# A change to a kernel

A Trainium2 kernel in raw Bass. Each change is traced through the code before it is run; then its result is given, and at the end why.

## The inputs

The reference program's inputs, by name, type and shape:

~~~text
x: float32 [8, 256, 128]
ctx_1024: float32 [8, 1601, 128]
itok_BxSx64_0_2047: int32 [8, 256, 64]
L0_xattn_Wq: float32 [128, 128]
L0_xattn_bq: float32 [128]
L0_xattn_Wkv: float32 [128, 256]
L0_xattn_bkv: float32 [256]
L0_xattn_Wo: float32 [128, 128]
L0_xattn_bo: float32 [128]
L0_ffn_w1: float32 [8, 352, 128]
L0_ffn_w2: float32 [8, 128, 352]
L0_ffn_w3: float32 [8, 352, 128]
L0_ffn_new_w1: float32 [1, 352, 128]
L0_ffn_new_w2: float32 [1, 128, 352]
L0_ffn_new_w3: float32 [1, 352, 128]
L0_ffn_gate_weight: float32 [8, 128]
L0_ffn_new_gate_weight: float32 [1, 128]
L0_ffn_gate_bias: float32 [1]
L1_xattn_W_q: float32 [128, 128]
L1_xattn_W_kv_down: float32 [128, 128]
L1_xattn_W_kv_up: float32 [256, 128]
L1_xattn_W_out: float32 [128, 128]
L1_ffn_gate_w: float32 [8, 128]
L1_ffn_w_gate: float32 [8, 128, 176]
L1_ffn_w_up: float32 [8, 128, 176]
L1_ffn_w_down: float32 [8, 176, 128]
L1_ffn_sw_gate: float32 [128, 176]
L1_ffn_sw_up: float32 [128, 176]
L1_ffn_sw_down: float32 [176, 128]
L1_ffn_shared_gate_w: float32 [1, 128]
~~~

## The kernel

This version passes the check below. Parts that the changes do not touch are left out, as marked.

~~~python
import numpy as np
import concourse.bass as bass
from concourse import mybir
from contextlib import ExitStack
P = 128
NB, NQ, D = 8, 256, 128
NS = NQ // P
NK = 1601
NK1 = 256
NIDX = 64
H, HD = 16, 8
NP = H // 2
SLOT = 64
KC = (NK + P - 1) // P
# ... lines 15 to 23 left out
EPS = 1e-5
NE = 9
# ... lines 26 to 37 stand in the diff
TWO_ONES = float(np.array([1.0, 1.0], np.float32).view(np.uint16)[1::2].copy().view(np.float32)[0])
# ... lines 39 to 45 stand in the diff
          Wq1, Wd1, Wu1, Wout1, gw1, wg, wu, wd, swg, swu, swd, sgw, out):
# ... lines 47 to 52 stand in the diff
            return es.enter_context(nc.sbuf_tensor(name, shape, dt))
        def psum(name, width):
            return es.enter_context(nc.psum_tensor(name, [P, width], f32))
        wq_sb, wkv_sb, wo_sb = sb("wq_sb", [P, D]), sb("wkv_sb", [P, 2 * D]), sb("wo_sb", [P, D])
        wq1T, wd1T, wu1T, wo1T = sb("wq1T", [P, D]), sb("wd1T", [P, D]), sb("wu1T", [P, 2 * D]), sb("wo1T", [P, D])
        bqs = sb("bqs", [P, D])
        bo_bc = sb("bo_bc", [P, D])
# ... lines 60 to 67 stand in the diff
        comb = sb("comb", [P, 2 * V1])
        xs = [sb(f"x{k}", [P, NS, D]) for k in range(3)]
        xn = sb("xn", [P, NS, D])
        xnT = [sb("xnT0", [P, NQ]), sb("xnT1", [P, NQ])]
# ... lines 72 to 88 left out
        w2_nat = kst[:, :, :].rearrange("p a k -> p (a k)").bitcast(f32)[:, 0:F0]
# ... lines 90 to 102 left out
        hid = sb("hid", [P, NHID, NQ])
        iota_i = hid[:, 0, 0:P].bitcast(i32)
        gT_nat = [hid[0:NE, 1 + k, 0:P] for k in range(2)]
        oT = sb("oT", [P, NQ])
# ... lines 107 to 116 left out
        maskT, maskq = sb("maskT", [P, KC1, NQ], bf16), sb("maskq", [P, NS, NK1], bf16)
        lz, le, ls = sb("lz", [P, NS, NE]), sb("le", [P, NS, NE]), sb("ls", [P, NS, NE])
        lneg, lsum, lrec = sb("lneg", [P, NS]), sb("lsum", [P, NS]), sb("lrec", [P, NS])
        top, topi, topf = sb("top", [P, NS, 8]), sb("topi", [P, NS, 8], u32), sb("topf", [P, NS, 2])
# ... lines 121 to 128 stand in the diff
        ctx_in_s, x_in, idx_in, k1st_in = (sem(n) for n in ("ctx_in", "x_in", "idx_in", "k1st_in"))
# ... lines 130 to 136 stand in the diff
        qres_ready, qst_ready, qres1_ready, qst1_ready = (sem(n) for n in ("qres_ready", "qst_ready", "qres1_ready", "qst1_ready"))
# ... lines 138 to 144 stand in the diff
            sem(n) for n in ("w_in", "w2_in", "w3_in", "stage_psum", "stage_dve", "stage_act", "const_ready", "pre_dve", "kst_one", "pre_bv", "pre_psum", "pre_bo"))
        class Steps:
# ... lines 147 to 157 left out
        w1b = [(w1T, w1_nat), (w3T, w3_nat)]
        stages = []
        for dst, nat in w1b:
            for c in range(0, NC0, 4):
# ... lines 162 to 174 stand in the diff
        for k in range(2):
            stages.append((gT[k][:, :], [gT_nat[k][:, :]]))
        PARTS = NS * NM
        NH0 = NP * PARTS
        NG = (KC + 1) // 2
        NGB = NP * NG
        O_AT, C_AT = 1, 2
# ... lines 182 to 216 stand in the diff
            at = []
            def put(t, kind, b, n=0):
                at.append((t, len(at), kind, b, n))
# ... lines 220 to 227 left out
            for b in range(NB):
                own, prep, chain = R * b, R * (b - 1), R * (b + 1)
# ... lines 230 to 254 left out
                for n in range(NCNT):
                    put(own + 2 * AT["dfs"] * n + AT["eq"], "eq", b, n)
                    put(own + 2 * AT["dfs"] * n + AT["cnt"], "cnt", b, n)
                put(own + AT["kk1"], "key", b, 4)
# ... lines 259 to 269 stand in the diff
                    put(chain + AT["all1"] + 0.7 * n, "all1", b, n)
                step = AT["pair"] if b < NB - 1 else AT["pairl"]
                for p in range(NP):
                    for kind in ("pair1", "q1", "s1", "mu", "w1", "c1"):
# ... lines 274 to 289 stand in the diff
            kind, b, n = ev
            if kind in F_NEED:
                fill[ev] = nfill
                nfill += F_NEED[kind]
            if kind in M_NEED:
                slot[ev] = nslot
                nslot += 1
# ... lines 297 to 302 stand in the diff
        at = {ev: k for k, ev in enumerate(EV)}
        given = {ev: at["hd", ev[1], ev[2]] if ev[0] == "gu" else at[ev] for ev in EV}
        last = [None] * NBANK
        f_free, u_free = {}, {}
        for ev in EV:
# ... lines 308 to 325 left out
        count = {ev: n for ev, (group, n) in serial.items()}
# ... lines 327 to 329 left out
        def _(sp):
# ... lines 331 to 341 left out
            sp.dma_start(w2_nat[:, 0:8 * I0].rearrange("p (e i) -> p e i", i=I0), w2.rearrange("e d i -> d e i")).then_inc(w_in, 16)
            sp.dma_start(w2_nat[:, 8 * I0:F0], nw2[0]).then_inc(w_in, 16)
# ... lines 344 to 351 left out
            sp.dma_start(bk_col[:, :], bkv[0:D].rearrange("(p a) -> p a", a=1)).then_inc(w2_in, 16)
            sp.dma_start(bv_col[:, :], bkv[D:2 * D].rearrange("(p a) -> p a", a=1)).then_inc(w2_in, 16)
            sp.dma_start(bo_bc[:, :], bo.partition_broadcast(P)).then_inc(w2_in, 16)
            sp.dma_start(bqs[:, :], bq.partition_broadcast(P)).then_inc(w2_in, 16)
            sp.dma_start(gb_bc[:, 8:9], gb.partition_broadcast(P)).then_inc(w2_in, 16)
            sp.dma_start(wq_sb[:, :], Wq).then_inc(w2_in, 16)
            sp.dma_start(wo_sb[:, :], Wo).then_inc(w2_in, 16)
# ... lines 359 to 378 stand in the diff
                    sp.dma_start(xs[b % 3][:, :, :], x[b:b + 1].rearrange("a (s p) d -> p (a s) d", p=P)).then_inc(x_in, 16)
                    if b >= 1:
                        sp.wait_ge(idxf_ready, b)
                    sp.dma_start(idx_i[:, :, :], itok[b:b + 1].rearrange("a (s p) k -> p (a s) k", p=P)).then_inc(idx_in, 16)
                elif kind == "ldc":
                    if b >= 1:
                        sp.wait_ge(f_psum, fill["ctx", b - 1, 3] + 1)
# ... lines 386 to 388 left out
                elif kind == "key":
                    nkey += 1
                    c0, w = (MMAX * n, min(MMAX, NK - n * MMAX)) if n < 4 else (0, NK1)
# ... lines 392 to 397 left out
                    for t in range(3):
                        dst = k_parts[b % 2, t] if n < 4 else k1_parts[t]
                        sp.dma_start(dst[:, c0:c0 + w], kpart[t][:, 0:w]).then_inc(kw_done, 16)
                    if n == 4:
                        sp.wait_ge(kw_done, 48 * nkey)
                        if b >= 1:
                            sp.wait_ge(f_psum, fill["s1", b - 1, NP - 1] + 1)
# ... lines 405 to 411 left out
                elif kind == "rel":
                    if n == 0:
                        sp.wait_ge(kw_done, 48 * count["key", b, 3])
                        if b == 0:
                            sp.wait_ge(kst_one, 2)
                    if b >= 1:
                        sp.wait_ge(f_psum, fill["s0", b - 1, NG * (2 * n + 2) - 1] + 1)
                    for term in range(NT):
                        src = k_parts[b % 2, KPART[term]].rearrange("(a h d) k -> h d a k", h=2, d=HD)
# ... lines 421 to 428 stand in the diff
        def _(pe):
            def keep_clock(n, bank=quarter[1]):
                for _ in range(n):
# ... lines 432 to 462 left out
            def free_bank(ev):
                if f_free[ev] > 0:
                    pe.wait_ge(f_read, f_free[ev])
                if u_free[ev] > 0:
                    pe.wait_ge(u_read, u_free[ev])
                return quarter[place[ev][0]]
# ... lines 469 to 482 left out
            def scores(b, g):
                p, j = divmod(g, NG)
                if j == 0:
                    pe.wait_ge(u_read, rel["q0", b, p] + 1)
# ... lines 487 to 490 left out
                for c in chunks(j):
                    kn = rows(c, NK)
                    for hh in range(2):
                        o = SLOT * hh
                        m = pe.matmul(own[hh][0:kn, (c % 2) * NQ:(c % 2 + 1) * NQ], kst[o:o + SLOT, p, c * P:c * P + kn],
                                      qp[o:o + SLOT, p % 2, :], start=True, stop=True)
                m.then_inc(f_psum, 1)
            def weigh(b, g):
                p, j = divmod(g, NG)
# ... lines 500 to 505 stand in the diff
                        q = QD * (2 * hh + c % 2)
                        m = pe.matmul(ob[q:q + V1, 0:NQ], vaug[b % 2][0:kn, c, 2 * p + hh, :],
                                      probs[0:kn, (2 * (NGB * b + g) + hh) % NPS, (c % 2) * NQ:(c % 2 + 1) * NQ],
                                      start=(j == 0), stop=(c + 2 >= KC), skip_group_check=True, tile_position=(0, q))
                m.then_inc(pv_done, 1)
            def max_pair(b, p):
                free_bank(("pair1", b, p))
                own = [quarter[q] for q in place["pair1", b, p]]
                if p == 0:
                    pe.wait_ge(k1st_in, 16 * 2 * NT * (b + 1))
                    pe.wait_ge(u_read, rel["mq", b, 0] + 1)
                pe.wait_ge(f_read, fill["all1", b, p // 4] + 1)
# ... lines 518 to 525 left out
            def scores1(b, p):
                pe.wait_ge(u_read, rel["q1", b, p] + 1)
# ... lines 528 to 535 left out
            def weigh1(b, p):
                bank = free_bank(("w1", b, p))
                pe.wait_ge(mulp, NP * b + p + 1)
                for c in range(KC1):
                    for hh in range(2):
                        q = QD * (2 * hh + c)
                        v = c * H * V1 + (2 * p + hh) * V1
                        m = pe.matmul(bank[q:q + QD, 0:NQ], v1_all[:, v:v + QD], probs1[:, (2 * p + hh) % 4, c * NQ:(c + 1) * NQ],
# ... lines 544 to 572 stand in the diff
                if g >= 4:
                    pe.wait_ge((stage_dve, stage_act)[g % 2], (g - 4) // 2 + 1)
# ... lines 575 to 580 left out
            for k in range(2):
                pe.wait_ge((stage_dve, stage_act)[k], (len(stages) + 1 - k) // 2)
            pe.wait_ge(w2_in, 16 * 8)
            pe.wait_ge(pre_bv, 1)
            pe.matmul(quarter[1][:, 0:D], xn[:, 0, :], wo_sb[:, :], start=True, stop=True).then_inc(pre_psum, 1)
            pe.wait_ge(pre_bo, 1)
            for ev in EV:
# ... lines 588 to 591 left out
                    scores(b, n)
                elif kind == "w0":
# ... lines 594 to 601 stand in the diff
                    context_T(free_bank(ev), n).then_inc(f_psum, 1)
                elif kind == "key" and n < 4:
                    bank = free_bank(ev)
                    pe.wait_ge(f_read, fill["ctx", b, n] + 1)
                    w = min(MMAX, NK - n * MMAX)
                    pe.matmul(bank[:, 0:w], wkv_sb[:, 0:D], ctxT[:, n * MMAX:n * MMAX + w], start=True, stop=True).then_inc(f_psum, 1)
                elif kind == "key":
                    bank = free_bank(ev)
                    pe.wait_ge(f_read, fill["lat", b, 0] + 1)
                    pe.matmul(bank[:, 0:NK1], wu1T[:, 0:D], cT[:, :], start=True, stop=True).then_inc(f_psum, 1)
                elif kind == "val":
                    bank = free_bank(ev)
                    pe.wait_ge(f_read, fill["ctx", b, n] + 1)
# ... lines 615 to 638 left out
                elif kind == "cnt":
                    cnt = free_bank(ev)[:, 0:QW * NS * KC1].rearrange("p (q n) -> p q n", n=NS * KC1)
# ... lines 641 to 712 left out
        def _(act):
            def copy(o, i):
                return act.activation(o, i, ACT.Copy)
            for g, (dst, srcs) in enumerate(stages):
                if g % 2 == 1:
                    act.wait_ge(stage_psum, g + 1)
                    np_, w = dst.shape
                    copy(dst, quarter[g % 4][0:np_, 0:w]).then_inc(stage_act, 1)
            act.wait_ge(stage_psum, len(stages))
            act.wait_ge(w2_in, 16 * 8)
            act.wait_ge(pre_dve, 11)
            for ev in EV:
# ... lines 725 to 729 left out
                if kind == "s0":
# ... lines 731 to 735 left out
                    own_banks = um[:, :].rearrange("p (h k) -> p h k", k=512)[0:kn, place[ev][0]:place[ev][-1] + 1, 0:w]
# ... lines 737 to 751 stand in the diff
                    copy(ctxT[:, n * MMAX:n * MMAX + w], bank[:, 0:w]).then_inc(f_read, 1)
                elif kind == "key":
                    c = count[ev]
# ... lines 755 to 792 left out
        def _(dve):
# ... lines 794 to 842 left out
            def queries0(bank, b, st):
# ... lines 844 to 847 left out
                dve.scalar_tensor_tensor(out=qs[:, :, :, :].rearrange("p s h d -> p s (h d)"),
                                         in0=bank[:, 0:NQ].rearrange("p (s n) -> p s n", s=NS), scalar=SCALE,
                                         in1=bqs[:, :].unsqueeze(1).to_broadcast([P, NS, D]), op0=ALU.mult, op1=ALU.add).then_inc(u_read, 1)
                dve.wait_ge(u_read, rel["pq0", b, 0] + 1)
                st.wait()
                high_parts(qst, st).then_inc(qres_ready, 1)
            def gate_scores1(bank, st):
# ... lines 855 to 857 left out
                dve.tensor_tensor(lz[:, :, 0:8], g[:, :, 0:8], lneg[:, :].unsqueeze(2).to_broadcast([P, NS, 8]), ALU.add).then_inc(u_read, 1)
            st = Steps(dve, dve_step)
            dve.memset(gb_bc[:, 0:8], 0.0).then_inc(pre_dve, 1)
            for k in range(2):
                dve.memset(vaug[k][:, :, :, HD:V1], 1.0).then_inc(pre_dve, 1)
            dve.memset(v1_all[:, :], 1.0).then_inc(pre_dve, 1)
            dve.memset(qst[:, :, :, :], 0.0).then_inc(pre_dve, 1)
# ... lines 865 to 873 stand in the diff
                    np_, w = dst.shape
                    dve.tensor_copy(dst, quarter[g % 4][0:np_, 0:w]).then_inc(stage_dve, 1)
            dve.wait_ge(stage_psum, len(stages))
# ... lines 877 to 882 left out
            dve.tensor_tensor(bo_bc[:, :], quarter[1][:, 0:D], bo_bc[:, :], ALU.add).then_inc(pre_bo, 1)
            dve.wait_ge(pre_dve, 11)
            st.wait()
            for ev in EV:
                kind, b, n = ev
                X = xs[b % 3]
                if kind in M_NEED:
                    bank = quarter[place[ev][0]]
                    pair = um[:, :].rearrange("p (h k) -> p h k", k=512)[:, place[ev][0]:place[ev][-1] + 1, :]
                    dve.wait_ge(m_psum, slot[ev] + 1)
                if kind == "part":
# ... lines 894 to 901 left out
                    if n % PARTS == PARTS - 1:
                        dve.wait_ge(u_read, rel[ev] + 1)
                        if own >= 2:
                            dve.wait_ge(m_ready, own - 1)
# ... lines 906 to 925 stand in the diff
                    dve.tensor_copy(qp[:, n % 2, :], bank.bitcast(bf16)[:, 0:NQ]).then_inc(u_read, 1)
                elif kind == "q1":
                    if NP * b + n >= 2:
                        dve.wait_ge(f_psum, fill["s1", b - (n < 2), (n - 2) % NP] + 1)
                    dve.tensor_copy(qp1[:, n % 2, :], bank.bitcast(bf16)[:, 0:NQ]).then_inc(u_read, 1)
                elif kind in ("c0", "c1"):
                    r = (raw, raw1)[kind == "c1"]
                    if n == 0 and b >= 1:
                        dve.wait_ge((at_ready, at1_ready)[kind == "c1"], b)
# ... lines 935 to 943 left out
                elif kind == "n4":
                    dve.wait_ge(x_in, 16 * (b + 1))
                    norm_stats(X, st)
                elif kind in ("n1", "n3"):
# ... lines 948 to 954 stand in the diff
                elif kind == "xT4":
                    if b >= 1:
                        dve.wait_ge(idxc_ready, b)
                    dve.tensor_copy(idx_t[:, :], bank[:, NQ:NQ + P]).then_inc(idxt_ready, 1)
                    dve.tensor_copy(xqT[:, :], bank[:, 0:NQ]).then_inc(u_read, 1)
                elif kind == "pq0":
                    queries0(bank, b, st)
                elif kind == "nm0":
                    dve.wait_ge(u_read, rel["c0", b, NP - 1] + 1)
                    normalise(raw, att, rec, st).then_inc(at_ready, 1)
                elif kind == "nm1":
                    dve.wait_ge(u_read, rel["c1", b, NP - 1] + 1)
                    normalise(raw1, att1, rec1, st).then_inc(at1_ready, 1)
                elif kind in ("aT0", "aT1"):
                    dve.tensor_copy(attT[:, :], bank[:, 0:NQ]).then_inc(u_read, 1)
                elif kind in ("o0", "o1"):
                    if kind == "o0":
                        dve.wait_ge(xb_ready, b + 1)
                    dve.tensor_tensor(X[:, :, :], bank[:, 0:NQ].rearrange("p (s d) -> p s d", s=NS), X[:, :, :], ALU.add).then_inc(u_read, 1)
                elif kind in ("xT1", "xT2"):
                    dve.tensor_copy(xnT[0][:, :], bank[:, 0:NQ]).then_inc(u_read, 1)
                elif kind == "xT3":
                    dve.tensor_copy(xnT[1][:, :], bank[:, 0:NQ]).then_inc(u_read, 1)
                elif kind == "gate0":
                    g = bank[:, 0:NS * NE].rearrange("p (s e) -> p s e", s=NS)
                    dve.tensor_tensor(ls[:, :, :], g, gb_bc[:, :].unsqueeze(1).to_broadcast([P, NS, NE]), ALU.add).then_inc(u_read, 1)
                    dve.wait_ge(u_read, rel[ev] + 1)
                    dve.tensor_scalar(lz[:, :, :], ls[:, :, :], -1.0, None, ALU.mult).then_inc(lz_ready, 1)
                elif kind == "gate1":
                    gate_scores1(bank, st)
# ... lines 985 to 992 stand in the diff
                elif kind == "mq":
                    dve.tensor_copy(maskq[:, :, :].rearrange("p s k -> p (s k)"), bank.bitcast(bf16)[:, 0:NS * NK1]).then_inc(u_read, 1)
                elif kind == "pq1":
                    st.do(dve.memset(qst1[:, :, :, KROWS:SLOT], 0.0))
                    dve.tensor_scalar(qs[:, :, :, :], bank[:, 0:NQ].rearrange("p (s h d) -> p s h d", s=NS, h=H), SCALE, None,
                                      ALU.mult).then_inc(u_read, 1)
                    dve.wait_ge(u_read, rel[ev] + 1)
                    st.wait()
                    high_parts(qst1, st).then_inc(qres1_ready, 1)
                elif kind == "mu":
                    k = (2 * n) % 4
                    dve.wait_ge(f_read, fill["s1", b, n] + 1)
                    dve.scalar_tensor_tensor(out=probs1[:, k:k + 2, :], in0=probs1[:, k:k + 2, :], scalar=BIG,
                                             in1=cntT[b % 2].rearrange("p c q -> p (c q)").unsqueeze(1).to_broadcast([P, 2, 512]),
                                             op0=ALU.min, op1=ALU.mult).then_inc(mulp, 1)
# ... lines 1008 to 1011 left out
        def _(pool):
# ... lines 1013 to 1059 left out
            pool.wait_ge(pre_dve, 11)
            pool.wait_ge(stage_psum, len(stages))
            for ev in EV:
                kind, b, n = ev
                X = xs[b % 3]
                if kind == "part" and n % PARTS == PARTS - 1:
# ... lines 1066 to 1071 stand in the diff
                        prev = NCNT * b + own - 2
                        pool.wait_ge(m_psum, slot["cnt", prev // NCNT, prev % NCNT] + 1)
# ... lines 1074 to 1082 left out
                elif kind == "xT4":
                    if b == 0:
                        pool.wait_ge(pre_bo, 1)
                    pool.wait_ge(ln_ready, norm_no("n4", b))
                    pool.tensor_tensor(X[:, :, :], X[:, :, :], bo_bc[:, :].unsqueeze(1).to_broadcast([P, NS, D]), ALU.add).then_inc(xb_ready, 1)
# ... lines 1088 to 1113 left out
def kernel(**inputs):
# ... lines 1115 to 1119 left out
    for name in _INS:
        a = _np.ascontiguousarray(inputs[name])
        arrays[f"in_{name}"] = a
        args.append(nc.dram_tensor(f"in_{name}", a.shape, mybir.dt.from_np(a.dtype), kind="ExternalInput").ap())
    args.append(nc.dram_tensor("out_0", (NB, NQ, D), mybir.dt.float32, kind="ExternalOutput").ap())
# ... lines 1125 to 1127 left out
~~~

## The check

Each version is built for the chip and then run in the instruction-level simulator with its race detector on. The run must end, and the outputs must be finite and agree with the reference within bounds. A version can fail by a data race, a semaphore race, a deadlock, NaN or inf, wrong values, a read of memory that it has not written, or a refusal by the build. The simulator fills memory that was never written with NaN and refuses most reads of bytes that still belong to an earlier tile.

## Change 1, to the kernel above

~~~diff
--- before.py
+++ after.py
@@ -26,12 +26,11 @@
 I0, I1 = 352, 176
 F0, F1 = NE * I0, NE * I1
 NC0 = (F0 + P - 1) // P
-J0 = 3
-TAIL = I1 - P
-NT1 = (NE + 1) // 2
+NC1 = (F1 + P - 1) // P
 NEG, BIG = -1e30, 3e38
 NPS = 6
-NHID = 8
+NHID = 6
+NCW = 5
 NBANK = 7
 QW, QG = 8, 4
 QD = 32
@@ -39,7 +38,7 @@
 NM = 4
 KM = (NK + NM - 1) // NM
 MMAX = 512
-AT = {'cl': 0.75, 'cl1': 0.75, 'y1': -0.803, 'y0': 0.0, 'turn': 2.997, 'early': 32, 'first': 8, 'side': 1, 'p0': -0.922, 'p0s': 1.05, 'pf': -2.88, 'pfs': 0.697, 'px': 0.0, 'pxs': 1.201, 'psn': 0.1, 'ldx': 2.094, 'ldc': 2, 'ctx': 4.4, 'ctxs': 3, 'key': 20.43, 'keys': 6, 'val': 2.2, 'vals': 1.96, 'rel': 47.968, 'rel3': 1.46, 'n4': 35.113, 'n4a': 36.446, 'xT4': 40.132, 'pq0': 45.745, 'idx': 52.742, 'lat': 14.821, 'all0': 50.579, 'all0s': 0.854, 'q00': -0.128, 'q0': -4.134, 'w0': 2.3, 'ev0': 1.4, 'c0': 2.45, 'dfs': 1.5, 'df': 0.6, 'eq': 4.381, 'cnt': 5.6, 'kk1': 48.096, 'kv1': 48.342, 'nm0': 2.7, 'aT0': 3.214, 'o0': 4.1, 'n1': 4.281, 'n1a': 5.081, 'xT1': 6.1, 'gate0': 7.0, 'le0': 8.1, 'rt0': 8.969, 'msk': 9.063, 'mq': 12.923, 'hd': 0.663, 'dn0': 2.2, 'dn1': 2.2, 'n2': 0.003, 'n2a': 1.906, 'xT2': 2.248, 'pq1': 2.606, 'all1': 5.709, 'pair0': 8.718, 'pair': 4.232, 'pairl': 1.495, 'pair1': -0.133, 'q1': 2.167, 's1': 3.149, 'mu': 3.717, 'w1': 5.642, 'c1': 7.454, 'nm1': 47.4, 'aT1': 48.3, 'o1': 48.455, 'n3': 49.3, 'n3a': 50.245, 'xT3': 51.385, 'gate1': 52.3, 'le1': 53.2, 'rt1': 55.07}
+AT = {'cl': 0.75, 'cl1': 0.75, 'y1': -0.803, 'y0': 0.0, 'turn': 2.997, 'early': 32, 'first': 8, 'side': 1, 'p0': -0.922, 'p0s': 1.05, 'pf': -2.88, 'pfs': 0.697, 'px': 0.0, 'pxs': 1.201, 'psn': 0.1, 'ldx': 2.094, 'ldc': 2, 'ctx': 4.4, 'ctxs': 3, 'key': 20.43, 'keys': 6, 'val': 2.2, 'vals': 1.96, 'rel': 47.968, 'rel3': 1.46, 'n4': 35.113, 'n4a': 36.446, 'xT4': 40.132, 'pq0': 45.745, 'idx': 52.742, 'lat': 14.821, 'all0': 50.579, 'all0s': 0.854, 'q00': -0.128, 'q0': -4.134, 'w0': 2.3, 'ev0': 1.4, 'c0': 2.45, 'dfs': 1.5, 'df': 0.6, 'eq': 4.381, 'cnt': 5.6, 'kk1': 48.096, 'kv1': 48.342, 'nm0': 2.7, 'aT0': 3.214, 'o0': 4.1, 'n1': 4.281, 'n1a': 5.081, 'xT1': 6.1, 'gate0': 7.0, 'le0': 8.1, 'rt0': 8.969, 'msk': 9.063, 'mq': 12.923, 'hd': 0.663, 'n2': 0.003, 'n2a': 1.906, 'xT2': 2.248, 'pq1': 2.606, 'all1': 5.709, 'pair0': 8.718, 'pair': 4.232, 'pairl': 1.495, 'pair1': -0.133, 'q1': 2.167, 's1': 3.149, 'mu': 3.717, 'w1': 5.642, 'c1': 7.454, 'nm1': 47.4, 'aT1': 48.3, 'o1': 48.455, 'n3': 49.3, 'n3a': 50.245, 'xT3': 51.385, 'gate1': 52.3, 'le1': 53.2, 'rt1': 55.07, 'ct0': 9.0, 'ct1': 55.3, 'cm': 1.4, 'dk0': 2.4, 'dk1': 3.6, 'cl0': 4.5, 'cl1n': 2.0}
 def rows(c, total):
     return min(P, total - c * P)
 def build(nc, x, ctx_in, itok, Wq, bq, Wkv, bkv, Wo, bo, w1, w2, w3, nw1, nw2, nw3, gw, ngw, gb,
@@ -47,6 +46,7 @@
     f32, bf16, i32, u32 = mybir.dt.float32, mybir.dt.bfloat16, mybir.dt.int32, mybir.dt.uint32
     ALU, ACT, AX = mybir.AluOpType, mybir.ActivationFunctionType, mybir.AxisListType.X
     k_parts = nc.dram_tensor("k_parts", [2, 3, P, NK], bf16, kind="Internal").ap()
+    cw_rows = nc.dram_tensor("cw_rows", [2, NE, NQ], f32, kind="Internal").ap()
     k1_parts = nc.dram_tensor("k1_parts", [3, P, NK1], bf16, kind="Internal").ap()
     with ExitStack() as es:
         def sb(name, shape, dt=f32):
@@ -60,8 +60,8 @@
         bk_col, bv_col = sb("bk_col", [P, 1]), sb("bv_col", [P, 1])
         gb_bc = sb("gb_bc", [P, NE])
         gT = [sb("gT0", [P, NE]), sb("gT1", [P, NE])]
-        w1T, w3T, w2T = sb("w1T", [P, F0]), sb("w3T", [P, F0]), sb("w2T", [P, NE * J0, D])
-        wg_sb, wu_sb, wd_sb = (sb(n, [P, NE + k, P]) for n, k in (("wg_sb", NT1), ("wu_sb", NT1), ("wd_sb", NE)))
+        w1T, w3T, w2T = sb("w1T", [P, F0]), sb("w3T", [P, F0]), sb("w2T", [P, NC0, D])
+        wg_sb, wu_sb, wd_sb = sb("wg_sb", [P, NC1 * P]), sb("wu_sb", [P, NC1 * P]), sb("wd_sb", [P, NC1, D])
         sq_nat = sb("sq_nat", [P, 5, P])
         ident, identb = sb("ident", [P, P]), sb("identb", [P, P], bf16)
         iota_f, iotab = sb("iota_f", [P, P]), sb("iotab", [P, P], bf16)
@@ -121,8 +121,11 @@
         wden, wrec, wtop = sb("wden", [P, NS]), sb("wrec", [P, NS]), sb("wtop", [P, NS, 2])
         pick = sb("pick", [P, NS, 2, NE])
         cw = [sb("cw0", [P, NS, NE]), sb("cw1", [P, NS, NE])]
+        cwT = [oT[0:NE, :], sb("cwT1", [P, NQ])[0:NE, :]]
+        cwb = sb("cwb", [P, NCW, NQ])
         um = psum("um", 512 * NBANK)
         ob = psum("ob", 512)
+        acc = ob[:, NQ:2 * NQ]
         quarter = [um[:, 512 * k:512 * (k + 1)] for k in range(NBANK)]
         def sem(name):
             return es.enter_context(nc.semaphore(name))
@@ -130,7 +133,7 @@
         kst_in = [sem(f"kst_in{c}") for c in range(NP // 2)]
         kw_done, out_stored = sem("kw_done"), sem("out_stored")
         mv_ready, rstd_ready, ln_ready = (sem(n) for n in ("mv_ready", "rstd_ready", "ln_ready"))
-        xb_ready, out_ready = (sem(n) for n in ("xb_ready", "out_ready"))
+        xb_ready = sem("xb_ready")
         f_psum, f_read, m_psum, u_read = (sem(n) for n in ("f_psum", "f_read", "m_psum", "u_read"))
         nm_ready, m_ready, pv_done, oT_ready, at_ready = (sem(n) for n in ("nm_ready", "m_ready", "pv_done", "oT_ready", "at_ready"))
         m1_ready, mulp, at1_ready = (sem(n) for n in ("m1_ready", "mulp", "at1_ready"))
@@ -138,7 +141,10 @@
         idxf_ready, idxt_ready, idxc_ready, onehot_ready, onediff_ready, mask_ready = (
             sem(n) for n in ("idxf_ready", "idxt_ready", "idxc_ready", "onehot_ready", "onediff_ready", "mask_ready"))
         lz_ready, le_ready, rt_ready = sem("lz_ready"), sem("le_ready"), sem("rt_ready")
-        gu_ready, th_ready = sem("gu_ready"), sem("th_ready")
+        gu_ready, th_ready, hw_ready, dn_done, acc_read = (
+            sem(n) for n in ("gu_ready", "th_ready", "hw_ready", "dn_done", "acc_read"))
+        cw_ready, cw_out = sem("cw_ready"), sem("cw_out")
+        cwb_in = [sem(f"cwb_in{k}") for k in range(NCW)]
         kf_ready, kp0_ready, kres_ready, kp1_ready, kp_ready = (sem(n) for n in ("kf_ready", "kp0_ready", "kres_ready", "kp1_ready", "kp_ready"))
         dve_step, pool_step = sem("dve_step"), sem("pool_step")
         w_in, w2_in, w3_in, stage_psum, stage_dve, stage_act, const_ready, pre_dve, kst_one, pre_bv, pre_psum, pre_bo = (
@@ -162,13 +168,11 @@
                 src = [nat[0:rows(k, F0), k, :] for k in range(c, min(c + 4, NC0))]
                 width = sum(rows(k, F0) for k in range(c, min(c + 4, NC0)))
                 stages.append((dst[:, c * P:c * P + width], src))
-        whole = [(e, j) for e in range(NE) for j in range(J0 - 1)]
-        for group, n in ((whole, P), ([(e, J0 - 1) for e in range(NE)], I0 - (J0 - 1) * P)):
-            for c in range(0, len(group), 4):
-                own = group[c:c + 4]
-                k = c if n == P else len(whole) + c
-                stages.append((w2T[0:n, k:k + len(own), :].rearrange("p c d -> p (c d)"),
-                               [w2_nat[:, e * I0 + j * P:e * I0 + j * P + n] for e, j in own]))
+        for c in range(0, NC0, 4):
+            own = range(c, min(c + 4, NC0))
+            n = rows(c, F0)
+            if n < P or rows(own[-1], F0) == P:
+                stages.append((w2T[0:n, c:own[-1] + 1, :].rearrange("p c d -> p (c d)"), [w2_nat[:, k * P:k * P + n] for k in own]))
         for dst, k in ((wq1T, 0), (wd1T, 1), (wo1T, 4)):
             stages.append((dst[:, :], [sq_nat[:, k, :]]))
         stages.append((wu1T[:, :], [sq_nat[:, 2, :], sq_nat[:, 3, :]]))
@@ -182,35 +186,37 @@
         NCNT = P // QW
         def chunks(j):
             return range(2 * j, min(2 * j + 2, KC))
-        chunk0 = [(0, e, j) for e in range(NE) for j in range(J0)]
-        chunk1 = []
-        for e in range(NE):
-            if e % 2 == 0:
-                chunk1.append((1, NE + e // 2, 0))
-            chunk1.append((1, e, 0))
-        CH = chunk0 + chunk1
-        NCH = len(CH)
+        NCH = NC0 + NC1
+        WIDTH = (I0, I1)
+        def layer(u):
+            return (0, u) if u < NC0 else (1, u - NC0)
         def chunk_rows(u):
-            l, e, j = CH[u]
-            if l == 0:
-                return min(P, I0 - j * P)
-            return P
-        def down_pieces(l, e):
-            if l == 0:
-                return [(chunk0.index((0, e, j)), 0, min(P, I0 - j * P), 2 * e + j if j < J0 - 1 else len(whole) + e) for j in range(J0)]
-            return [(len(chunk0) + chunk1.index((1, k, 0)), 0, P, at) for k, at in ((e, e), (NE + e // 2, NE + e))]
-        def last_down(own):
-            b, u = divmod(own, NCH)
-            return "dn", b, max(e for e in range(2 * NE) if u in [piece[0] for piece in down_pieces(*divmod(e, NE))])
+            l, c = layer(u)
+            return rows(c, F0) if l == 0 else P
+        def owners(u):
+            l, c = layer(u)
+            first, last = c * P // WIDTH[l], min((c * P + P - 1) // WIDTH[l], NE - 1)
+            if first == last:
+                return [(first, 0, P)]
+            cut = last * WIDTH[l] - c * P
+            return [(first, 0, cut), (last, cut, P)]
+        tiles, tile_of = [], {}
+        for u in list(range(NC0, NCH)) + list(range(NC0)):
+            if len(owners(u)) == 1 and tiles and tiles[-1][0] == layer(u)[0] and tiles[-1][1] == owners(u):
+                tiles[-1][2].append(u)
+            else:
+                tiles.append((layer(u)[0], owners(u), [u]))
+            tile_of[u] = len(tiles) - 1
+        NT_L1 = sum(1 for t in tiles if t[0] == 1)
         F_NEED = {"s0": 1, "s1": 1, "ctx": 1, "key": 1, "val": 1, "lat": 1, "kv1": 1, "all0": 1, "all1": 1, "w1": 1}
         M_NEED = {"part": 2, "pair1": 2, "xT4": 1, "pq0": 1, "mq": 1, "aT0": 1, "o0": 1, "xT1": 1, "gate0": 1, "xT2": 1, "pq1": 1,
-                  "aT1": 1, "o1": 1, "xT3": 1, "gate1": 1, "dn": 1, "q0": 1, "c0": 1, "cnt": 1, "q1": 1, "c1": 1}
+                  "aT1": 1, "o1": 1, "xT3": 1, "gate1": 1, "ct0": 1, "ct1": 1, "q0": 1, "c0": 1, "cnt": 1, "q1": 1, "c1": 1}
         SERIAL = ("key", "n4a", "n1a", "n2a", "n3a", "le0", "le1")
         XL = 56.0
         CL, C1 = AT["cl"], AT["cl1"]
         Y1 = XL + AT["y1"]
-        Y0 = Y1 + C1 * len(chunk1) + AT["y0"]
-        R = Y0 + CL * len(chunk0) + AT["turn"]
+        Y0 = Y1 + C1 * NC1 + AT["y0"]
+        R = Y0 + CL * NC0 + AT["turn"]
         EARLY, FIRST = int(AT["early"]), int(AT["first"])
         SIDE = int(AT["side"])
         def order():
@@ -259,11 +265,16 @@
                 put(own + AT["kv1"], "kv1", b)
                 for kind in ("nm0", "aT0", "o0", "n1", "n1a", "xT1", "gate0", "le0", "rt0", "msk", "mq"):
                     put(own + XL + AT[kind], kind, b)
-                for u in range(len(chunk0)):
+                put(own + XL + AT["ct0"], "ct0", b)
+                for u in range(NC0):
                     put(own + Y0 + CL * u, "gu", b, u)
                     put(own + Y0 + CL * u + AT["hd"], "hd", b, u)
-                for e in range(NE):
-                    put(own + Y0 + CL * (J0 * e + 2) + AT["dn0"], "dn", b, e)
+                    put(own + Y0 + CL * u + AT["cm"], "cm", b, u)
+                    put(max(own + Y0 + CL * u + AT["dk0"], own + Y1 + C1 * (NC1 - 1) + AT["dk1"] + 0.3 + 0.01 * u), "dk", b, u)
+                for n in range(NT_L1, len(tiles)):
+                    put(max(own + Y0 + CL * (tiles[n][2][0] - AT["cl0"]), own + XL + AT["ct0"] + 0.01 * (n - NT_L1 + 1),
+                            own + Y1 + C1 * (tiles[NT_L1 - 1][2][0] - NC0 - AT["cl1n"]) + 0.01 * (n - NT_L1 + 1)), "cl", b, n)
+                put(own + Y0 + CL * (NC0 - 1) + AT["dk0"] + 0.1, "acc", b, 0)
                 for kind in ("n2", "n2a", "xT2", "pq1"):
                     put(chain + AT[kind], kind, b)
                 for n in range(2):
@@ -274,16 +285,46 @@
                         put(chain + AT["pair0"] + step * p + AT[kind], kind, b, p)
                 for kind in ("nm1", "aT1", "o1", "n3", "n3a", "xT3", "gate1", "le1", "rt1"):
                     put(chain + AT[kind], kind, b)
-                for v in range(len(chunk1)):
-                    put(chain + Y1 + C1 * v, "gu", b, len(chunk0) + v)
-                    put(chain + Y1 + C1 * v + AT["hd"], "hd", b, len(chunk0) + v)
-                for e in range(NE):
-                    v = chunk1.index((1, e, 0))
-                    put(chain + Y1 + C1 * v + AT["dn1"], "dn", b, NE + e)
-                put(chain + Y1 + C1 * (len(chunk1) - 1) + AT["dn1"] + 0.1, "out", b)
+                put(chain + AT["ct1"], "ct1", b)
+                for v in range(NC1):
+                    put(chain + Y1 + C1 * v, "gu", b, NC0 + v)
+                    put(chain + Y1 + C1 * v + AT["hd"], "hd", b, NC0 + v)
+                    put(chain + Y1 + C1 * v + AT["cm"], "cm", b, NC0 + v)
+                    put(chain + Y1 + C1 * v + AT["dk1"], "dk", b, NC0 + v)
+                for n in range(NT_L1):
+                    put(max(chain + Y1 + C1 * (tiles[n][2][0] - NC0 - AT["cl1n"]), chain + AT["ct1"] + 0.01 * (n + 1)), "cl", b, n)
+                put(chain + Y1 + C1 * (NC1 - 1) + AT["dk1"] + 0.1, "acc", b, 1)
+                put(chain + Y1 + C1 * (NC1 - 1) + AT["dk1"] + 0.2, "out", b)
             at.sort(key=lambda v: (v[0], v[1]))
             return [(kind, b, n) for _, _, kind, b, n in at]
         EV = order()
+        turn, users, loads = {}, {}, {}
+        for kind in ("gu", "hd", "cm", "dk", "cl", "acc"):
+            for k, ev in enumerate(v for v in EV if v[0] == kind):
+                turn[ev] = k
+        for ev in EV:
+            if ev[0] == "cm":
+                assert turn[ev] == turn["gu", ev[1], ev[2]] == turn["hd", ev[1], ev[2]] == turn["dk", ev[1], ev[2]]
+                users["cl", ev[1], tile_of[ev[2]]] = turn[ev] + 1
+        cl_order = [ev for ev in EV if ev[0] == "cl"]
+        slot_count = [0] * NCW
+        for k, ev in enumerate(cl_order):
+            slot_count[k % NCW] += len(tiles[ev[2]][1])
+            loads[ev] = slot_count[k % NCW]
+        acc_before, w0_before = {}, {}
+        nacc, nw0, summing = 0, 0, False
+        for ev in EV:
+            if ev[0] == "acc":
+                nacc += 1
+            elif ev[0] in ("dk", "w0", "out", "n2"):
+                acc_before[ev] = nacc
+            nw0 += ev[0] == "w0"
+            if ev[0] == "dk":
+                w0_before[ev] = nw0 // NG
+            if ev[0] == "dk":
+                assert summing == (layer(ev[2])[1] > 0) and nw0 % NG == 0
+                summing = layer(ev[2])[1] < (NC0, NC1)[layer(ev[2])[0]] - 1
+            assert ev[0] != "w0" or not summing
         fill, slot, rel, place, u_free, serial = {}, {}, {}, {}, {}, {}
         nfill = nslot = nrel = 0
         for ev in EV:
@@ -297,6 +338,8 @@
             if kind in M_NEED or kind == "hd":
                 rel["gu" if kind == "hd" else kind, b, n] = nrel
                 nrel += 1
+            if kind in ("ct0", "ct1"):
+                serial[ev] = ("ct", 1 + sum(1 for g in serial.values() if g[0] == "ct"))
             group = "norm" if kind in ("n4a", "n1a", "n2a", "n3a") else "le" if kind in ("le0", "le1") else kind if kind == "key" else None
             if group:
                 serial[ev] = (group, 1 + sum(1 for g in serial.values() if g[0] == group))
@@ -359,20 +402,14 @@
             def load_late():
                 sp.wait_ge(pre_dve, 11)
                 for dst, a, s in ((wg_sb, wg, swg), (wu_sb, wu, swu)):
-                    sp.dma_start(dst[:, 0:8, :], a[:, :, 0:P].rearrange("e d i -> d e i")).then_inc(w3_in, 16)
-                    sp.dma_start(dst[:, 8, :], s[:, 0:P]).then_inc(w3_in, 16)
-                    for h in range(2):
-                        sp.dma_start(dst[:, NE:NE + 4, SLOT * h:SLOT * h + TAIL],
-                                     a.rearrange("(k h) d i -> h d k i", h=2)[h, :, :, P:I1]).then_inc(w3_in, 16)
-                    sp.dma_start(dst[:, NE + 4, 0:TAIL], s[:, P:I1]).then_inc(w3_in, 16)
-                sp.dma_start(wd_sb[:, 0:8, :], wd[:, 0:P, :].rearrange("e i d -> i e d")).then_inc(w3_in, 16)
-                sp.dma_start(wd_sb[:, 8, :], swd[0:P, :]).then_inc(w3_in, 16)
-                for h in range(2):
-                    sp.dma_start(wd_sb[SLOT * h:SLOT * h + TAIL, NE:NE + 8, :].rearrange("p (k h) d -> p k h d", h=2)[:, :, h, :],
-                                 wd.rearrange("(k h) i d -> h i k d", h=2)[h, P:I1, :, :]).then_inc(w3_in, 16)
-                sp.dma_start(wd_sb[0:TAIL, 2 * NE - 1, :], swd[P:I1, :]).then_inc(w3_in, 16)
+                    sp.dma_start(dst[:, 0:8 * I1].rearrange("p (e i) -> p e i", i=I1), a.rearrange("e d i -> d e i")).then_inc(w3_in, 16)
+                    sp.dma_start(dst[:, 8 * I1:F1], s).then_inc(w3_in, 16)
+                sp.dma_start(wd_sb[:, 0:NC1 - 2, :], wd.rearrange("e i d -> (e i) d").rearrange("(c p) d -> p c d", p=P)).then_inc(w3_in, 16)
+                sp.dma_start(wd_sb[:, NC1 - 2, :], swd[0:P, :]).then_inc(w3_in, 16)
+                sp.dma_start(wd_sb[0:I1 - P, NC1 - 1, :], swd[P:I1, :]).then_inc(w3_in, 16)
             nkey = 0
-            for kind, b, n in EV:
+            for ev in EV:
+                kind, b, n = ev
                 if kind == "ldx":
                     if b >= 3:
                         sp.wait_ge(out_stored, 16 * (b - 2))
@@ -421,8 +458,23 @@
                         for hh in range(2):
                             r = SLOT * hh + HD * term
                             sp.dma_start(kst[r:r + HD, 2 * n:2 * n + 2, 0:NK], src[hh, :, 2 * n:2 * n + 2, :]).then_inc(kst_in[n], 16)
+                elif kind in ("ct0", "ct1"):
+                    l = int(kind[-1])
+                    sp.wait_ge(u_read, rel[ev] + 1)
+                    if b >= 1:
+                        sp.wait_ge(hw_ready, users["cl", b - 1, (len(tiles), NT_L1)[l] - 1])
+                    sp.dma_start(cw_rows[l], cwT[l]).then_inc(cw_out, 16)
+                elif kind == "cl":
+                    l, own, _ = tiles[n]
+                    k = turn[ev]
+                    if n in (0, NT_L1):
+                        sp.wait_ge(cw_out, 16 * count[f"ct{l}", b, 0])
+                    if k >= NCW:
+                        sp.wait_ge(hw_ready, users[cl_order[k - NCW]])
+                    for e, r0, r1 in own:
+                        sp.dma_start(cwb[r0:r1, k % NCW, :], cw_rows[l, e, :].partition_broadcast(r1 - r0)).then_inc(cwb_in[k % NCW], 16)
                 elif kind == "out":
-                    sp.wait_ge(out_ready, b + 1)
+                    sp.wait_ge(acc_read, acc_before[ev])
                     sp.dma_start(out[b:b + 1].rearrange("a (s p) d -> p (a s) d", p=P), xs[b % 3][:, :, :]).then_inc(out_stored, 16)
             sp.wait_ge(out_stored, 16 * NB)
         @block.tensor
@@ -500,6 +552,8 @@
                 pe.wait_ge(f_read, fill["s0", b, g] + 1)
                 if j == 0 and NP * b + p >= 1:
                     pe.wait_ge(oT_ready, NP * b + p)
+                if g == 0 and acc_before["w0", b, g] >= 1:
+                    pe.wait_ge(acc_read, acc_before["w0", b, g])
                 for c in chunks(j):
                     kn = rows(c, NK)
                     for hh in range(2):
@@ -544,29 +598,31 @@
                                       start=True, stop=True, tile_position=(0, q))
                 m.then_inc(f_psum, 1)
             def gate_up(b, u):
-                l, e, j = CH[u]
+                l, c = layer(u)
                 n = chunk_rows(u)
-                if l == 0 and u == 0:
-                    pe.wait_ge(u_read, rel["xT1", b, 0] + 1)
-                if u == len(chunk0):
-                    pe.wait_ge(u_read, rel["xT3", b, 0] + 1)
+                if c == 0:
+                    pe.wait_ge(u_read, rel[("xT1", "xT3")[l], b, 0] + 1)
                 g = free_bank(("gu", b, u))
-                if b == 0 and u == len(chunk0):
-                    pe.wait_ge(w3_in, 16 * 15)
-                wa, wb = ([w[:, e * I0 + j * P:e * I0 + j * P + n] for w in (w1T, w3T)] if l == 0 else [w[:, e, 0:n] for w in (wg_sb, wu_sb)])
+                if b == 0 and l == 1 and c == 0:
+                    pe.wait_ge(w3_in, 16 * 7)
+                wa, wb = [w[:, c * P:c * P + n] for w in ((w1T, w3T), (wg_sb, wu_sb))[l]]
                 pe.matmul(g[0:n, 0:NQ], wa, xnT[l][:, :], start=True, stop=True)
                 pe.matmul(g[0:n, NQ:2 * NQ], wb, xnT[l][:, :], start=True, stop=True).then_inc(gu_ready, 1)
-            def down(b, e):
-                l, own = divmod(e, NE)
-                bank = free_bank(("dn", b, e))
-                pieces = down_pieces(l, own)
-                pe.wait_ge(u_read, rel["gu", b, max(u for u, _, _, _ in pieces)] + 1)
-                w = (w2T, wd_sb)[l]
-                for s in range(NS):
-                    for k, (u, r0, r1, at) in enumerate(pieces):
-                        m = pe.matmul(bank[:, s * P:(s + 1) * P], hid[r0:r1, (NCH * b + u) % NHID, s * P:(s + 1) * P], w[r0:r1, at, :],
-                                      start=(k == 0), stop=(k == len(pieces) - 1))
-                m.then_inc(m_psum, 1)
+            def down(b, u):
+                l, c = layer(u)
+                n = chunk_rows(u)
+                own = turn["dk", b, u]
+                pe.wait_ge(hw_ready, own + 1)
+                if c == 0:
+                    if own == 0:
+                        pe.wait_ge(pre_dve, 11)
+                    else:
+                        pe.wait_ge(acc_read, acc_before["dk", b, u])
+                    pe.wait_ge(oT_ready, w0_before["dk", b, u])
+                for s in range(NS):
+                    m = pe.matmul(acc[:, s * P:(s + 1) * P], hid[0:n, own % NHID, s * P:(s + 1) * P], (w2T, wd_sb)[l][0:n, c, :],
+                                  start=(c == 0 and s == 0), stop=(c == (NC0, NC1)[l] - 1), skip_group_check=True)
+                m.then_inc(dn_done, 1)
             pe.wait_ge(const_ready, 2)
             pe.wait_ge(w_in, 16 * 16)
             for g, (dst, srcs) in enumerate(stages):
@@ -594,8 +650,15 @@
                     weigh(b, n)
                 elif kind == "gu":
                     gate_up(b, n)
-                elif kind == "dn":
+                elif kind == "dk":
                     down(b, n)
+                elif kind in ("ct0", "ct1"):
+                    bank = free_bank(ev)
+                    l = int(kind[-1])
+                    pe.wait_ge(cw_ready, count[ev])
+                    for s in range(NS):
+                        m = pe.transpose(bank[0:NE, s * P:(s + 1) * P], cw[l][:, s, :], ident[:, :])
+                    m.then_inc(m_psum, 1)
                 elif kind == "ctx":
                     if n == 0:
                         pe.wait_ge(ctx_in_s, 32 * (b + 1))
@@ -737,15 +800,17 @@
                     k = (2 * own) % NPS
                     act.activation(probs[0:kn, k:k + 2, 0:w], own_banks, ACT.Exp).then_inc(f_read, 1)
                 elif kind == "gu":
-                    own, nr = NCH * b + n, chunk_rows(n)
+                    own, nr = turn[ev], chunk_rows(n)
                     act.wait_ge(gu_ready, own + 1)
                     if own >= NHID:
-                        act.wait_ge(m_psum, slot[last_down(own - NHID)] + 1)
+                        act.wait_ge(dn_done, own - NHID + 1)
                     act.activation(hid[0:nr, own % NHID, :], quarter[place[ev][0]][0:nr, 0:NQ], ACT.Silu).then_inc(th_ready, 1)
                 elif kind == "ev0":
                     act.wait_ge(pv_done, NGB * b + NG * (n + 1))
                     if NP * b + n >= 1:
                         act.wait_ge(m_psum, slot["c0", b - (n == 0), (n - 1) % NP] + 1)
+                    if n == 0 and b >= 1:
+                        act.wait_ge(cw_out, 16 * count["ct0", b - 1, 0])
                     copy(oT[:, :], ob[:, 0:NQ]).then_inc(oT_ready, 1)
                 elif kind == "ctx":
                     w = min(MMAX, NK - n * MMAX)
@@ -865,9 +930,9 @@
             dve.memset(neg_half[:, :, :], -0.5).then_inc(pre_dve, 1)
             dve.memset(euler[:, :, :], float(np.e)).then_inc(pre_dve, 1)
             dve.memset(ob[:, :], 0.0).then_inc(pre_dve, 1)
-            dve.memset(wg_sb[:, NE:NE + NT1, :], 0.0).then_inc(pre_dve, 1)
-            dve.memset(wu_sb[:, NE:NE + NT1, :], 0.0).then_inc(pre_dve, 1)
-            dve.memset(wd_sb[:, NE:2 * NE, :], 0.0).then_inc(pre_dve, 1)
+            dve.memset(wg_sb[:, F1:NC1 * P], 0.0).then_inc(pre_dve, 1)
+            dve.memset(wu_sb[:, F1:NC1 * P], 0.0).then_inc(pre_dve, 1)
+            dve.memset(wd_sb[:, NC1 - 1, :], 0.0).then_inc(pre_dve, 1)
             for g, (dst, srcs) in enumerate(stages):
                 if g % 2 == 0:
                     dve.wait_ge(stage_psum, g + 1)
@@ -906,20 +971,15 @@
                         dve.tensor_reduce(nm[:, p % 2, :, :].rearrange("p s h -> p (s h)"), mx[:, p % 2, :, :, :].rearrange("p s h j -> p (s h) j"),
                                           AX, ALU.min).then_inc(nm_ready, 1)
                 elif kind == "hd":
-                    own, nr = NCH * b + n, chunk_rows(n)
+                    own, nr = turn[ev], chunk_rows(n)
                     g, h = quarter[place["gu", b, n][0]], hid[0:nr, own % NHID, :]
                     dve.wait_ge(th_ready, own + 1)
                     dve.tensor_tensor(h, h, g[0:nr, NQ:2 * NQ], ALU.mult).then_inc(u_read, 1)
-                elif kind == "dn":
-                    l, e = divmod(n, NE)
-                    if e > 0:
-                        dve.wait_ge(u_read, rel["dn", b, n - 1] + 1)
-                    for s in range(NS):
-                        m = dve.scalar_tensor_tensor(out=X[:, s, :], in0=bank[:, s * P:(s + 1) * P], scalar=cw[l][:, s, e:e + 1], in1=X[:, s, :],
-                                                     op0=ALU.mult, op1=ALU.add)
-                    m.then_inc(u_read, 1)
-                    if n == 2 * NE - 1:
-                        dve.wait_ge(u_read, rel[ev] + 1).then_inc(out_ready, 1)
+                elif kind == "acc":
+                    dve.wait_ge(dn_done, 1 + turn["dk", b, NC0 - 1 if n == 0 else NCH - 1])
+                    dve.tensor_tensor(X[:, :, :], acc.rearrange("p (s d) -> p s d", s=NS), X[:, :, :], ALU.add).then_inc(acc_read, 1)
+                elif kind in ("ct0", "ct1"):
+                    dve.tensor_copy(cwT[int(kind[-1])], bank[0:NE, 0:NQ]).then_inc(u_read, 1)
                 elif kind == "q0":
                     if NP * b + n >= 2:
                         dve.wait_ge(f_psum, fill["s0", b - (n < 2), NG * ((n - 2) % NP) + NG - 1] + 1)
@@ -948,7 +1008,7 @@
                     dve.wait_ge(u_read, rel[{"n1": "o0", "n3": "o1"}[kind], b, 0] + 1)
                     norm_stats(X, st)
                 elif kind == "n2":
-                    dve.wait_ge(u_read, rel["dn", b, NE - 1] + 1)
+                    dve.wait_ge(acc_read, acc_before[ev])
                     norm_stats(X, st)
                 elif kind in ("n4a", "n1a", "n2a", "n3a"):
                     norm_apply(count[ev], X)
@@ -985,8 +1045,10 @@
                     dve.wait_ge(u_read, rel[ev] + 1).then_inc(lz_ready, 1)
                 elif kind == "rt0":
                     routing(0, b, st)
+                    dve.wait_ge(dve_step, st.n).then_inc(cw_ready, 1)
                 elif kind == "rt1":
                     routing(1, b, st)
+                    dve.wait_ge(dve_step, st.n).then_inc(cw_ready, 1)
                 elif kind == "msk":
                     dve.wait_ge(u_read, rel["cnt", b, NCNT - 1] + 1)
                     dve.tensor_scalar(maskT[:, :, :], cntT[b % 2][:, :, :], 0.0, NEG, ALU.is_equal, ALU.mult).then_inc(mask_ready, 1)
@@ -1066,6 +1128,14 @@
                     p = n // PARTS
                     pool.wait_ge(nm_ready, NP * b + p + 1)
                     max_parts(qst, nm[:, p % 2, :, :], p, m_ready, NP * b + p + 1, st)
+                elif kind == "cm":
+                    own, nr = turn[ev], chunk_rows(n)
+                    cl = "cl", b, tile_of[n]
+                    k = turn[cl] % NCW
+                    pool.wait_ge(cwb_in[k], 16 * loads[cl])
+                    pool.wait_ge(u_read, rel["gu", b, n] + 1)
+                    h = hid[0:nr, own % NHID, :]
+                    pool.tensor_tensor(h, h, cwb[0:nr, k, :], ALU.mult).then_inc(hw_ready, 1)
                 elif kind == "df":
                     own, q = divmod(QG * n, QW)
                     if q == 0 and NCNT * b + own >= 2:
~~~

### Trace

1. Hunks in order.
- Constants: `J0`, `TAIL`, `NT1` go; `NC1`, `NCW = 5` arrive; `NHID` 8 to 6; `AT` loses `dn0/dn1`, gains `ct0, ct1, cm, dk0, dk1, cl0, cl1n`.
- New DRAM `cw_rows`. `w2T`, `wg_sb`, `wu_sb`, `wd_sb` reshaped.
- `cwT` (slot 0 aliases `oT`), `cwb`, and `acc = ob[:, NQ:2 * NQ]`.
- Semaphores: `out_ready` goes; `hw_ready, dn_done, acc_read, cw_ready, cw_out`, five `cwb_in` come.
- `w2T` staging, chunk and tile tables, need tables, event times, bookkeeping, `ct` counts.
- SP loads, `ct`, `cl`, `out`; PE `weigh`, `gate_up`, `down`, `ct`; ACT `gu`, `ev0`; DVE memsets, `hd`, `acc`, `ct`, `n2`, `rt`; Pool `cm`.

2. Shapes. F0 = 3168, so NC0 = 25 with a last chunk of 96 rows. F1 = 1584, so NC1 = 13 with 48 real rows last. SBUF per partition: `w2T` -1 KiB, `wg_sb`/`wu_sb` -1 KiB together, `wd_sb` -2.5 KiB, `hid` -2 KiB; `cwT1` +1, `cwb` +5. Net is -0.5 KiB, so space does not grow. PSUM remains seven banks plus `ob`; `acc` is the second half of `ob`'s 2 KiB.

3. Weight loads. `wd_sb[:, 0:NC1 - 2, :]` is 11 chunks, 8*176 = 1408 = 11*128. `swd[0:P]` fills chunk 11 and 48 rows fill chunk 12. Columns 1584 to 1663 of `wg_sb`/`wu_sb` and all of chunk 12 of `wd_sb` are memset first, and SP waits `pre_dve` 11; three memsets replace three, so 11 still holds. DMAs: 2 + 2 + 3 = 7, matching `pe.wait_ge(w3_in, 16 * 7)`. The padded rows give silu(0)*0 against zero weights.

4. `w2T` staging: c = 0, 4, ..., 20 take four full chunks; c = 24 has n = 96 and passes `n < P`. `w2_nat` column f is e*352 + i, the same order as `w1T` columns, so chunk c of `hid` meets chunk c of `w2T`. One output of 4*128 columns fits a bank.

5. Tiles. Does every row of `cwb` get the right expert? Layer 1 chunk 1 (128 to 255): cut = 176-128 = 48, experts 0 and 1. Chunk 5: cut 64. Chunks 11 and 12 both give `[(8, 0, P)]` and merge, so NT_L1 = 12. Layer 0 gives 15 tiles, the last being chunks 22, 23, 24, where `min(..., NE - 1)` keeps expert 8. Total 27. The pieces always cover 0 to 128, so no unwritten row is read by `cm`.

6. `cwb` slots. `loads` counts one per piece, and the wait is `16 * loads[cl]`, so a split tile needs both DMAs. Reuse: `sp.wait_ge(hw_ready, users[cl_order[k - NCW]])`, with `users` holding the last chunk's turn + 1. No later DMA on a slot's semaphore is in flight when an earlier total is awaited. The skill page on DMA says only the full 16 means landed and warns about sharing in flight; here the next issue follows the consumer.

7. Can SP deadlock there? Within a period Y1 = 55.197, Y0 = 64.947. Tile 12 at 65.01 needs layer 1 chunk 7's `cm` at 61.85. Tile 16 (chunk 6) at 66.07 needs chunk 12's `cm` at 65.6. Tile 17 (chunk 8) at 67.57 needs chunk 1 at 67.10. Tile 26 (chunk 22) at 78.07 needs chunk 15 at 77.60. Every awaited `cm` stands earlier in `EV`, so all engines walk towards it in order. `cl` precedes its own `cm` (65.01 against 66.35), and `cm` precedes `dk`. No cycle shows.

8. `cw_rows`. Write for batch b waits `hw_ready` for batch b-1's last tile of that layer (26 or 11), so Pool has consumed all earlier reads. The first read of each layer waits `cw_out` at `count`. `ct1` at 55.3 and `ct0` at 65.0 alternate like `rt1` (55.07) and `rt0` (64.97), so `cw_ready` counts agree.

9. `cwT[0]` is `oT`. Overwriting it at `ct0`: DVE has already waited `m_psum` for `c0` of the last pair, which is PE's last read of `oT`. The next ACT write, `ev0` with n = 0, waits `cw_out` for `ct0` of b-1. `cwT[1]`: before the next `ct1`, DVE passed `acc`, which waits `dn_done`, behind `hw_ready`, `cwb_in` and SP's `cw_out` wait. Both aliases are ordered.

10. `hid` turns. The assert demands equal turns for `gu`, `hd`, `cm`, `dk`. `dk` for layer 0 starts at max(67.347, 68.097), after layer 1's last `dk` at 67.797 and `acc` at 67.897, then rises. Slot reuse: ACT waits `dn_done` own-5, i.e. turn own-6 finished. Layer 0 u = 5 (68.697) needs layer 1 v = 12 (67.797); u = 6 (69.447) needs u = 0 (68.097). No forward wait. `cm` waits `u_read` for `hd`, and PE waits `hw_ready` own+1.

11. `acc` flags. c = 0, s = 0 has start and clears the bits of the whole bank on four quadrants; s = 1 has start off on cleared columns and overwrites, and chunks 1 onwards add. This is the PSUM page's idiom of `first_mm` only on the first matmul in the bank. Does an open `weigh` group lose its bits? `assert ev[0] != "w0" or not summing` and `nw0 % NG == 0` forbid overlap. The `w0` put lines are left out; XL = 56 is consistent with 56 groups, the last `w0` near 57.3, before 58.797. The exact order is not printed, so the assertion remains a small build risk.

12. Collisions on `ob`'s bank. ACT's `ev0` read against `dk`: `pe.wait_ge(oT_ready, w0_before[...])`, 8 per batch. DVE's `acc` read against later PE writes: `acc_read` at c == 0 and at `weigh` g == 0. ACT's next `ev0` sits behind `pv_done`. The first `dk` waits `pre_dve` for the memset of `ob`. All pairs are closed.

13. Residual sums. `acc` adds into `xs[b % 3]` after `dn_done` for turn of chunk 24 or 37. `n2` and `out` wait `acc_read` at a count that includes it: `acc` 0 at 85.447 precedes `n2` at 86.697, and `out` follows `acc` 1 by 0.1. Weighting `hid` per token before the sum equals the old weighting after it.

14. Operands. Pool multiplies SBUF by SBUF; `acc` has one PSUM input; the fp32 transpose writes [9, 128]; arbitrary partition starts occur only in DMAs. `rt0` uses `dve.wait_ge(dve_step, st.n).then_inc(cw_ready, 1)`; `Steps` and `routing` are left out, so whether the final write of `cw` is counted by `st` cannot be shown.

15. Weighing. No printed line yields a fault. The riskiest new access is PE summing into `acc` inside `ob`'s bank; it is closed by the `oT_ready` and `acc_read` waits in `down` and `weigh`, with `oT` reuse closed by ACT's `cw_out` wait. What remains is unseen: `st.n` coverage (a race on `cw`) and the placement of `w0`. The forecast is a pass.

Verdict before the run: it passes the check (chance of passing: 82 in 100).

### Result

The version passed the check.

## Why change 1 passed

A near version deadlocked:

~~~text
DeadlockException: Deadlock detected!
simulate(): machine quiescent with 11 timeline(s) still parked — deadlock:
  Core 0: SP waits for an instruction of its own.
  Core 0: SP is stuck at I-248 (DMACopy, kernel.py:474): cw_out (Sem145) is 0 and must be >= 16. SP I-253 (DMACopy, kernel.py:465) would add 16, but comes 4 instructions after this wait, on the same engine; 15 more instructions would add to it.
  Core 0: PE is stuck at I-2858 (EventSemaphore, just before kernel.py:622): hw_ready (Sem141) is 0 and must be >= 1. PL I-22831 (TensorTensor, kernel.py:1137) would add 1, but comes 1 instruction after I-22830, where PL is stuck; 303 more instructions would add to it.
[cut]
~~~

From that version to this one:

~~~diff
--- before.py
+++ after.py
@@ -273,5 +273,6 @@
                     put(max(own + Y0 + CL * u + AT["dk0"], own + Y1 + C1 * (NC1 - 1) + AT["dk1"] + 0.3 + 0.01 * u), "dk", b, u)
                 for n in range(NT_L1, len(tiles)):
-                    put(own + Y0 + CL * (tiles[n][2][0] - AT["cl0"]), "cl", b, n)
+                    put(max(own + Y0 + CL * (tiles[n][2][0] - AT["cl0"]), own + XL + AT["ct0"] + 0.01 * (n - NT_L1 + 1),
+                            own + Y1 + C1 * (tiles[NT_L1 - 1][2][0] - NC0 - AT["cl1n"]) + 0.01 * (n - NT_L1 + 1)), "cl", b, n)
                 put(own + Y0 + CL * (NC0 - 1) + AT["dk0"] + 0.1, "acc", b, 0)
                 for kind in ("n2", "n2a", "xT2", "pq1"):
@@ -292,5 +293,5 @@
                     put(chain + Y1 + C1 * v + AT["dk1"], "dk", b, NC0 + v)
                 for n in range(NT_L1):
-                    put(chain + Y1 + C1 * (tiles[n][2][0] - NC0 - AT["cl1n"]), "cl", b, n)
+                    put(max(chain + Y1 + C1 * (tiles[n][2][0] - NC0 - AT["cl1n"]), chain + AT["ct1"] + 0.01 * (n + 1)), "cl", b, n)
                 put(chain + Y1 + C1 * (NC1 - 1) + AT["dk1"] + 0.1, "acc", b, 1)
                 put(chain + Y1 + C1 * (NC1 - 1) + AT["dk1"] + 0.2, "out", b)
~~~

SP issues in `EV` order, so the `cw_rows` store of a `ct` event must precede the `cl` event whose DMA waits `cw_out` for it. The easiest break is putting a `cl` too early; the added `own + XL + AT["ct0"] + 0.01 * (n - NT_L1 + 1)` and `chain + AT["ct1"] + 0.01 * (n + 1)` prevent it.

In the near version tile 12 sat at 64.947 - 0.75*4.5 = 61.572 while `ct0` sat at 65.0. Tiles 12, 13 and 14 (61.572, 63.072, 63.822) therefore came before the store. The message shows this: SP stuck at I-248 wanting `cw_out` 16, and I-253, which would add it, behind on the same engine. PE and Pool then starve: `hw_ready` stays 0. Layer 1 had the same fault, 55.197 - 1.5 = 53.697 against `ct1` at 55.3.

Here tile 12 stands at 65.01 and tile 0 at 55.31. The third term, 61.957 for tile 12, would keep layer 0's loads behind layer 1's last at 61.947, but with these figures the `ct0` term is always the larger and already does so. The rule, that a wait must not stand before the only instructions that could satisfy it when those are on its own engine, comes from the code and the message. The slot waits on `hw_ready` also look back to earlier `cm` events.

On a chip. No chip run of this version is shown, and a pass in the simulator leaves that open.

The trace in hindsight. The forecast was right. The deciding figures are in the trace: step 7 has tile 12 at 65.01, produced by the `max` term, and step 8 put `ct0` at 65.0. Neither step asked outright whether SP's store precedes the load that waits on it, which was the live risk; they tested the `hw_ready` slot waits and the alternation of the counts. 

Step 11 guessed the place of the last `w0` from left-out lines, and step 14 left `st.n` open. The pass settles that the assertions hold in the build and that the race detector saw no fault on `cw` in this run.

To carry over. When a time-sorted event list sets each engine's instruction order, check with numbers that every event signalling a semaphore stands before the same engine's event that waits on it.
